# Batching the squared-norm matmuls per tile, with the ring of squares extended into the scan history buffer

A Trainium2 kernel in raw Bass, reviewed for correctness before it was run.

## The reference

~~~python
import numpy as np
import jax
import jax.numpy as jnp
def _softmax(x, axis=-1):
    return jax.nn.softmax(x, axis=axis)
def _gelu(x):
    return jax.nn.gelu(x, approximate=True)
def _silu(x):
    return jax.nn.silu(x)
def _sigmoid(x):
    return jax.nn.sigmoid(x)
def _layernorm(x, axis=-1, eps=1e-05):
    m = jnp.mean(x, axis=axis, keepdims=True)
    v = jnp.var(x, axis=axis, keepdims=True)
    return (x - m) / jnp.sqrt(v + eps)
def _scatter_add(tgt, idx, src, axis=0):
    return tgt.at[idx].add(src)
def _segment_sum(src, seg, n):
    return jax.ops.segment_sum(src, seg, n)
kernel_name = 'mk_seq_preln_d1_jaxref_r8_647397'
def setup_inputs(seed: int=0):
    np.random.seed(seed)
    _w = jnp.asarray
    def _L0_attn_setup():
        import jax, jax.numpy as jnp
        import numpy as np
        D_MODEL = 128
        EXPAND = 2
        D_INNER = EXPAND * D_MODEL
        D_HEAD = 64
        N_HEADS = D_INNER // D_HEAD
        D_STATE = 128
        D_CONV = 4
        PARAM_DIM = 1
        BC_DIM = N_HEADS * 4 * D_STATE
        IN_DIM = 2 * D_INNER + N_HEADS * PARAM_DIM + BC_DIM
        DT_MIN, DT_MAX = (0.0001, 0.1)
        THETA_BOUND = float(np.pi)
        K_MAX = 0.5
        EPS = 1e-08
        def _l2norm(t):
            return t / jnp.sqrt(jnp.sum(t * t, axis=-1, keepdims=True) + EPS)
        key = jax.random.key(seed)
        ks = jax.random.split(key, 9)
        x = jax.random.normal(ks[0], (2, 256, D_MODEL), jnp.float32)
        W_in = jax.random.normal(ks[1], (IN_DIM, D_MODEL), jnp.float32) / np.sqrt(D_MODEL)
        dw_weight = jax.random.normal(ks[2], (D_INNER, D_CONV), jnp.float32) / np.sqrt(D_CONV)
        dw_bias = jax.random.uniform(ks[3], (D_INNER,), jnp.float32, -0.5, 0.5)
        W_out = jax.random.normal(ks[4], (D_MODEL, D_INNER), jnp.float32) / np.sqrt(D_INNER)
        skip = jnp.ones((D_INNER,), jnp.float32)
        dt_bias = jax.random.normal(ks[5], (N_HEADS,), jnp.float32) * 0.5
        theta_raw = jax.random.normal(ks[6], (N_HEADS, D_STATE), jnp.float32)
        k_raw = jax.random.normal(ks[7], (N_HEADS, D_STATE), jnp.float32)
        return dict(x=x, W_in=W_in, dw_weight=dw_weight, dw_bias=dw_bias, W_out=W_out, skip=skip, dt_bias=dt_bias, theta_raw=theta_raw, k_raw=k_raw)
    _L0_attn_in = _L0_attn_setup()
    def _L0_ffn_setup():
        import jax, jax.numpy as jnp
        import numpy as np
        D = 128
        H = 256
        E = 8
        TOP_K = 2
        N_SHARED = 1
        B, S = (2, 128)
        key = jax.random.key(seed)
        ks = jax.random.split(key, 12)
        sc = 0.02
        return {'hidden': jax.random.normal(ks[0], (B, S, D), jnp.float32), 'router_w': jax.random.normal(ks[1], (D, E), jnp.float32) * sc, 'router_b': jnp.zeros((E,), jnp.float32), 'sw1': jax.random.normal(ks[2], (D, H), jnp.float32) * sc, 'sb1': jnp.zeros((H,), jnp.float32), 'sw2': jax.random.normal(ks[3], (H, D), jnp.float32) * sc, 'sb2': jnp.zeros((D,), jnp.float32), 'rw1': jax.random.normal(ks[4], (E, D, H), jnp.float32) * sc, 'rb1': jnp.zeros((E, H), jnp.float32), 'rw2': jax.random.normal(ks[5], (E, H, D), jnp.float32) * sc, 'rb2': jnp.zeros((E, D), jnp.float32)}
    _L0_ffn_in = _L0_ffn_setup()
    _d = {'L0_attn_x': _L0_attn_in['x'], 'L0_attn_W_in': _L0_attn_in['W_in'], 'L0_attn_dw_weight': _L0_attn_in['dw_weight'], 'L0_attn_dw_bias': _L0_attn_in['dw_bias'], 'L0_attn_W_out': _L0_attn_in['W_out'], 'L0_attn_skip': _L0_attn_in['skip'], 'L0_attn_dt_bias': _L0_attn_in['dt_bias'], 'L0_attn_theta_raw': _L0_attn_in['theta_raw'], 'L0_attn_k_raw': _L0_attn_in['k_raw'], 'L0_ffn_router_w': _L0_ffn_in['router_w'], 'L0_ffn_router_b': _L0_ffn_in['router_b'], 'L0_ffn_sw1': _L0_ffn_in['sw1'], 'L0_ffn_sb1': _L0_ffn_in['sb1'], 'L0_ffn_sw2': _L0_ffn_in['sw2'], 'L0_ffn_sb2': _L0_ffn_in['sb2'], 'L0_ffn_rw1': _L0_ffn_in['rw1'], 'L0_ffn_rb1': _L0_ffn_in['rb1'], 'L0_ffn_rw2': _L0_ffn_in['rw2'], 'L0_ffn_rb2': _L0_ffn_in['rb2']}
    _x0 = _d['L0_attn_x']
    _d['L0_attn_x'] = jax.random.normal(jax.random.fold_in(jax.random.key(seed), 1), (1, 2048, 128), dtype=_x0.dtype)
    del _x0
    return _d
def reference(L0_attn_x, L0_attn_W_in, L0_attn_dw_weight, L0_attn_dw_bias, L0_attn_W_out, L0_attn_skip, L0_attn_dt_bias, L0_attn_theta_raw, L0_attn_k_raw, L0_ffn_router_w, L0_ffn_router_b, L0_ffn_sw1, L0_ffn_sb1, L0_ffn_sw2, L0_ffn_sb2, L0_ffn_rw1, L0_ffn_rb1, L0_ffn_rw2, L0_ffn_rb2):
    def _L0_attn_ref(x, W_in, dw_weight, dw_bias, W_out, skip, dt_bias, theta_raw, k_raw):
        import jax, jax.numpy as jnp
        import numpy as np
        D_MODEL = 128
        EXPAND = 2
        D_INNER = EXPAND * D_MODEL
        D_HEAD = 64
        N_HEADS = D_INNER // D_HEAD
        D_STATE = 128
        D_CONV = 4
        PARAM_DIM = 1
        BC_DIM = N_HEADS * 4 * D_STATE
        IN_DIM = 2 * D_INNER + N_HEADS * PARAM_DIM + BC_DIM
        DT_MIN, DT_MAX = (0.0001, 0.1)
        THETA_BOUND = float(np.pi)
        K_MAX = 0.5
        EPS = 1e-08
        def _l2norm(t):
            return t / jnp.sqrt(jnp.sum(t * t, axis=-1, keepdims=True) + EPS)
        B, L, _ = x.shape
        proj = x @ W_in.T
        z, xc, dt_raw, bc = jnp.split(proj, [D_INNER, 2 * D_INNER, 2 * D_INNER + N_HEADS], axis=-1)
        xc = jnp.pad(xc.transpose(0, 2, 1), ((0, 0), (0, 0), (D_CONV - 1, 0)))
        xc = jax.lax.conv_general_dilated(xc, dw_weight[:, None, :], (1,), 'VALID', feature_group_count=D_INNER)
        u = jax.nn.silu(xc + dw_bias[None, :, None]).transpose(0, 2, 1)
        u = u.reshape(B, L, N_HEADS, D_HEAD)
        dt = jnp.clip(jax.nn.softplus(dt_raw + dt_bias), DT_MIN, DT_MAX)
        bc = bc.reshape(B, L, N_HEADS, 2, 2 * D_STATE)
        Bm = _l2norm(bc[..., 0, :])
        Cm = _l2norm(bc[..., 1, :])
        By, Bv = (Bm[..., :D_STATE], Bm[..., D_STATE:])
        Cy, Cv = (Cm[..., :D_STATE], Cm[..., D_STATE:])
        theta = THETA_BOUND * jax.nn.sigmoid(theta_raw)
        A = theta * theta
        kdamp = K_MAX * jax.nn.sigmoid(k_raw)
        def step(carry, inp):
            y, v = carry
            u_t, dt_t, By_t, Bv_t, Cy_t, Cv_t = inp
            dt4 = dt_t[:, :, None, None]
            denom = 1.0 + dt_t[:, :, None] * kdamp + dt_t[:, :, None] ** 2 * A
            v = (v - dt4 * A[None, :, None, :] * y + dt4 * u_t[..., None] * Bv_t[:, :, None, :]) / denom[:, :, None, :]
            y = y + dt4 * v + dt4 * u_t[..., None] * By_t[:, :, None, :]
            o = jnp.einsum('bhpn,bhn->bhp', y, Cy_t) + jnp.einsum('bhpn,bhn->bhp', v, Cv_t)
            return ((y, v), o)
        init = (jnp.zeros((B, N_HEADS, D_HEAD, D_STATE), x.dtype), jnp.zeros((B, N_HEADS, D_HEAD, D_STATE), x.dtype))
        xs = (u.transpose(1, 0, 2, 3), dt.transpose(1, 0, 2), By.transpose(1, 0, 2, 3), Bv.transpose(1, 0, 2, 3), Cy.transpose(1, 0, 2, 3), Cv.transpose(1, 0, 2, 3))
        _, o = jax.lax.scan(step, init, xs)
        o = o.transpose(1, 0, 2, 3).reshape(B, L, D_INNER)
        y_inner = o + skip * u.reshape(B, L, D_INNER)
        out = y_inner * jax.nn.silu(z) @ W_out.T
        return out
    def _L0_ffn_ref(hidden, router_w, router_b, sw1, sb1, sw2, sb2, rw1, rb1, rw2, rb2):
        import jax, jax.numpy as jnp
        import numpy as np
        D = 128
        H = 256
        E = 8
        TOP_K = 2
        N_SHARED = 1
        B, S = (2, 128)
        b, s, d = hidden.shape
        T = b * s
        flat = hidden.reshape(T, d)
        router_logits = flat @ router_w + router_b
        router_probs = jax.nn.softmax(router_logits, axis=-1)
        topk_probs, topk_idx = jax.lax.top_k(router_probs, TOP_K)
        weights = jnp.zeros_like(router_probs).at[jnp.arange(T)[:, None], topk_idx].add(topk_probs)
        sh = jax.nn.gelu(flat @ sw1 + sb1, approximate=False)
        shared_out = (sh @ sw2 + sb2) / N_SHARED
        h1 = jax.nn.gelu(jnp.einsum('td,edh->teh', flat, rw1) + rb1[None], approximate=False)
        expert_out = jnp.einsum('teh,ehd->ted', h1, rw2) + rb2[None]
        mixed = jnp.einsum('ted,te->td', expert_out, weights)
        return (shared_out + mixed).reshape(b, s, d)
    x = L0_attn_x
    x = x + _L0_attn_ref(_layernorm(x, axis=-1), L0_attn_W_in, L0_attn_dw_weight, L0_attn_dw_bias, L0_attn_W_out, L0_attn_skip, L0_attn_dt_bias, L0_attn_theta_raw, L0_attn_k_raw)
    x = x + _L0_ffn_ref(_layernorm(x, axis=-1), L0_ffn_router_w, L0_ffn_router_b, L0_ffn_sw1, L0_ffn_sb1, L0_ffn_sw2, L0_ffn_sb2, L0_ffn_rw1, L0_ffn_rb1, L0_ffn_rw2, L0_ffn_rb2)
    return x
_drawn_inputs = setup_inputs
def setup_inputs(seed=0):
    import zlib
    import numpy as np
    out = dict(_drawn_inputs(seed))
    spreads = {'L0_attn_skip': (1.0, 0.2),
     'L0_ffn_router_b': (0.0, 0.678),
     'L0_ffn_sb1': (0.0, 0.556),
     'L0_ffn_sb2': (0.0, 0.1),
     'L0_ffn_rb1': (0.0, 0.8),
     'L0_ffn_rb2': (0.0, 0.375)}
    factors = {'L0_attn_dt_bias': 8.0,
     'L0_attn_theta_raw': 4.536,
     'L0_attn_k_raw': 8.0,
     'L0_ffn_router_w': 2.856,
     'L0_ffn_rw1': 7.074,
     'L0_ffn_rw2': 6.306,
     'L0_ffn_sw1': 3.096}
    for name, (base, spread) in spreads.items():
        noise = np.random.default_rng([zlib.crc32(name.encode()), seed]).standard_normal(out[name].shape)
        drawn = base * np.exp(spread * noise) if base else spread * noise
        out[name] = jnp.asarray(drawn.astype(out[name].dtype))
    for name, factor in factors.items():
        out[name] = (out[name] * factor).astype(out[name].dtype)
    return out
~~~

## The kernel before

This version passed the check below.

Parts that the change does not touch are left out, as marked.

~~~python
from contextlib import ExitStack
import concourse.bass as bass
from concourse import mybir
F32 = mybir.dt.float32
ALU = mybir.AluOpType
ACT = mybir.ActivationFunctionType
AX = mybir.AxisListType
T, DM = 2048, 128
NH, HD, NS = 4, 64, 128
DI = NH * HD
TAPS = 4
NE, NX, HF = 8, 9, 256
TS = 128
GT = 4
NT, NG = T // TS, T // (TS * GT)
KP = GT * NH
GC = GT * TS
SL = TS + 1
MID = TS // 2
PC = KP * SL
DT_MIN, DT_MAX = 1e-4, 0.1
E_MAX = 0.11
PI = 3.141592653589793
K_MAX = 0.5
EPS_LN, EPS_L2 = 1e-5, 1e-8
HALO = TAPS - 1
COL_Z, COL_U, COL_DT, COL_BC = 0, DI, 2 * DI, 2 * DI + NH
DS = MID // 2
SKIP_SLOT, EXPERT_SLOT, EXPERT_SLOTS, FILL_SLOT = 8, 9, 6, 43
MAT_OPS = 14
ROUTER_STAGES = 8
STEP_OPS = 2 * DS
ST = 4 * KP * 2
RING, CHUNK = 16, 8
CHUNKS = DS // CHUNK
CONV_AFTER = ((0, 3), (1, 6), (2, 8), (3, 8))
FILLS = ((0, 16), (16, 8), (24, 8))
FILL_OPS = 8 * len(FILLS)
PRODUCTS, NORMS, NORMS_C, TAIL, TAIL_T, OUT = 1, 2, 4, 4, 6, 7
MASK, UBAR, GATES, TILE_OUT, STATE_SUM, STATE = 2, 3, 5, 6, 7, 3
MID_STEPS = KP + OUT + 1
L_U, L_Z, L_US = KP + 4, KP + 4, KP + 6
P_FIRST = (KP + 1, KP + 2)
F_INV, F_BETA, F_DEN, F_ALPHA = KP + 2, KP + 3, KP + 3, KP + 4
(F_STATS, F_XN, F_XNT, F_LOGITS, F_EXP, F_LOG1P, F_ROWS, F_BCAST, F_LOG, F_SCAN, F_CENTRE) = (
    1, 2, 3, 5, 6, 7, 8, 9, 13, 15, 17)
def due(g, k, lag):
    c, r = divmod(k - lag - (NH - 1), NH)
    return [GT * g + c] if r == 0 and 0 <= c < GT else []
def view(t, offset, *dims):
    full = t[:]
    return bass.AP(tensor=full.tensor, offset=full.offset + offset,
                   ap=[list(full.ap[0])] + [[s, n] for s, n in dims])
def build(nc, x, w_inT, dw_wT, dw_bT, w_outT, skipT_in, dt_bias, theta_rawT, k_rawT,
          router_w, router_b, sw1, sb1T, sw2, sb2, rw1, rb1T, rw2, rb2, out):
    ctx = ExitStack()
    with ctx:
        def sb(name, *shape, dtype=F32):
            return ctx.enter_context(nc.sbuf_tensor(name, list(shape), dtype))
        def sem(name):
            return ctx.enter_context(nc.semaphore(name))
# ... lines 62 to 79 left out
        causal = sb("causal", TS, TS)
        ones = sb("ones", 128, 1)
        eps_l2 = sb("eps_l2", 128, 1)
        mhalf = sb("mhalf", 128, 8)
# ... lines 84 to 90 left out
        lx = sb("lx", 128, KP)
        le = sb("le", 128, KP)
        lp = [sb(f"lp{i}", 128, KP) for i in range(2)]
        dtts = [sb(f"dtt{i}", 128, KP) for i in range(2)]
        dtr = sb("dtr", KP, TS)
        lden = sb("lden", NS, PC)
        de = sb("de", NS, 2 * PC)
        ab = sb("ab", NS, 2 * PC)
        DTN, LCS = 1, PC
        szT = sb("szT", 128, 2, GC)
        uT = sb("uT", 128, 2, GC)
        us = sb("us", 128, GT, DI)
        pr = sb("pr", NS, 4 * PC)
        hist = sb("hist", NS, RING * ST)
        start = sb("start", NS, ST)
        tp = sb("tp", NS, 2 * ST)
        tf = [sb(f"tf{i}", 128, GT * NE * NE) for i in range(2)]
        sqs = sb("sqs", NS, 2 * 4 * TS)
        sq = [sqs[:, i * 4 * TS:(i + 1) * 4 * TS].rearrange("p (j t) -> p j t", j=4)
              for i in range(2)]
        mm = [sb(f"mm{i}", NS, 4, 2, TS) for i in range(2)]
        big = sb("big", 128, 16 * 2 * TS)
        part = lambda i: big[:, i * 2 * TS:(i + 1) * 2 * TS].rearrange("p (i t) -> p i t", i=2)
        wt = [part(i) for i in range(8)]
        vt = [sb(f"vt{i}", NS, 2, TS) for i in range(2)]
        vts = [part(8 + i) for i in range(8)]
        gtm = sb("gtm", TS, 8 * TS)
        gts = [gtm[:, i * TS:(i + 1) * TS] for i in range(8)]
        rrow = sb("rrow", 128, 2, TS)
        nsq = sb("nsq", 128, 2, NH)
        rinv = sb("rinv", 128, 2, NH)
        rcb = sb("rcb", 128, 2, TS)
        gate = [sb(f"gate{i}", 128, 2, TS) for i in range(2)]
        rts = sb("rts", 128, 2, 2, NS)
        du = sb("du", 128, NH)
        ub = [sb(f"ub{i}", 128, DI) for i in range(2)]
        xi = [sb(f"xi{i}", NS, 2, DI) for i in range(2)]
        zz = sb("zz", NS, 2, DI)
# ... lines 129 to 147 left out
        w9T = sb("w9T", NX, GC)
        hh = [t[:].rearrange("p (i t) -> p i t", i=2) for t in (gtm, sqs)]
        def bank(name):
            return ctx.enter_context(nc.psum_tensor(name, [128, 512], F32))
        BC = [bank("BC0"), bank("BC1")]
        GG = bank("GG")
        VT = bank("VT")
        RR = bank("RR")
        OO = bank("OO")
        YY = [RR, OO]
        HB = [bank("HB0"), bank("HB1")]
        ld_x = [sem(f"ld_x{g}") for g in range(NG)]
        ld_s, ld_u, ld_w, ld_f, st_out = sem("ld_s"), sem("ld_u"), sem("ld_w"), sem("ld_f"), sem("st_out")
        cst, cst_g, prep, prep_a = sem("cst"), sem("cst_g"), sem("prep"), sem("prep_a")
        taps_done = sem("taps_done")
        ln_var, ln_rstd, ln_xn = sem("ln_var"), sem("ln_rstd"), sem("ln_xn")
        h_ready, h_free = sem("h_ready"), sem("h_free")
        dt_e, dt_exp, dt_done = sem("dt_e"), sem("dt_exp"), sem("dt_done")
        den_done, ln_den, lcum, de_done, ab_done = (sem(s) for s in
                                                    ("den_done", "ln_den", "lcum", "de_done", "ab_done"))
        skip_done = sem("skip_done")
        inv_done = sem("inv_done")
        tr_done, x_done = sem("tr_done"), sem("x_done")
        scan_done, inv_den, beta_done = sem("scan_done"), sem("inv_den"), sem("beta_done")
        mat_p, mat_d, mat_e, step, conv, fill = (sem(s) for s in ("mat_p", "mat_d", "mat_e", "step", "conv", "fill"))
        bc_ready, sq_done, vc_done, mul_done, wv_done = (sem(s) for s in
            ("bc_ready", "sq_done", "vc_done", "mul_done", "wv_done"))
        gv_done, gm_done, vt_done, row_done, ub_done, gate_done = (sem(s) for s in
            ("gv_done", "gm_done", "vt_done", "row_done", "ub_done", "gate_done"))
        r_done, tail_done, rts_done, rt_done, z_done, y1_done, y3_done, op_done, x2_done, xi_done = (sem(s) for s in
            ("r_done", "tail_done", "rts_done", "rt_done", "z_done", "y1_done", "y3_done", "op_done", "x2_done",
             "xi_done"))
        router_d = sem("router_d")
        lg_c, el_done, w9_done, y_ready, acc = (sem(s) for s in ("lg_c", "el_done", "w9_done", "y_ready", "acc"))
        dve_chain, pool_chain = sem("dve_chain"), sem("pool_chain")
        def coef2(f, kind, second):
            slot = MID + 1 + second if f else MID - second
            return view(ab, kind * PC + slot, (SL, KP), (2 if f else -2, DS))
        c1 = lambda f, second: coef2(f, 1 - f, second)
        c2 = lambda f, second: coef2(f, f, second)
        def entry(f, row, operand):
            comp = lambda role: f if role == "x" else 1 - f
            return view(big, ((2 * f + comp(operand)) * 2 + comp(row)) * DS * KP, (DS, KP), (1, DS))
        scr = lambda f, i: view(mm[f], i * DS * KP, (DS, KP), (1, DS))
        scr_x = lambda f: view(hist, f * DS * KP, (DS, KP), (1, DS))
        def fill_part(fill_op, scratch, i0, n, part):
            row = lambda f, comp, out: view(pr, comp * 2 * PC + (MID + 2 * i0 + out if f else MID - 2 * i0 - out),
                                            (SL, 2 * KP), (2 if f else -2, n))
            coef = lambda f, kind: view(ab, kind * PC + (MID + 1 + 2 * i0 if f else MID - 2 * i0),
                                        (SL, KP), (0, 2), (2 if f else -2, n))
            tmp = lambda f: view(scratch[f], 0, (n, 2 * KP), (1, n))
            what, f = divmod(part, 2)
            if what == 0:
# ... lines 201 to 213 left out
        USE = {}
        def plan(*name):
            USE[name] = len(USE)
        def plan_early(g, k):
            if k == F_XNT:
# ... lines 219 to 230 left out
        for g in range(NG):
            for k in range(MID_STEPS):
                for tile in due(g, k, NORMS):
                    plan("norms", tile)
                for tile in due(g, k, NORMS_C):
                    plan("normsC", tile)
                if g + 1 < NG:
# ... lines 238 to 248 left out
            for e in range(NX):
# ... lines 250 to 252 left out
                plan("hidden", g, e, 1)
        h_read_of = lambda *name: USE[name] + 1
        @block.sync
        def _(sp):
# ... lines 257 to 292 left out
        LD_S, LD_U, LD_W, LD_F = 3 * 16, 2 * 16, 4 * 16, 11 * 16
        @block.tensor
        def _(pe):
# ... lines 296 to 374 left out
            def expert_out(g, e):
# ... lines 376 to 381 left out
                for c in range(GT):
                    for i in range(2):
                        last = pe.matmul(yb[:, c * TS:(c + 1) * TS], h[:, i, c * TS:(c + 1) * TS], w2[:, e, i, :],
                                         start=(i == 0), stop=(i == 1 and e != NE))
                    if e == NE:
                        last = pe.matmul(yb[:, c * TS:(c + 1) * TS], w9T[:, c * TS:(c + 1) * TS], b2[:],
                                         start=False, stop=True)
                last.then_inc(y_ready, 1)
            def proj(q):
                g, k = divmod(q, KP)
                c, h = divmod(k, NH)
                if q >= 2:
                    pe.wait_ge(mul_done, q - 1)
                b = BC[q % 2]
                xt = xnTs[g % 2][:, HALO + c * TS:HALO + (c + 1) * TS]
                for j in range(4):
                    col = COL_BC + h * 4 * NS + (0, 2, 1, 3)[j] * NS
                    last = pe.matmul(b[:, j * TS:(j + 1) * TS], winT[:, col:col + NS], xt, start=True, stop=True)
                last.then_inc(bc_ready, 1)
            def norms(q):
                h = q % NH
                tile = q // NH
                if q:
                    pe.wait_ge(vt_done, q)
                if h == 0 and tile:
                    pe.wait_ge(row_done, tile)
                pe.wait_ge(sq_done, q + 1)
                for i in range(2):
                    pe.matmul(VT[32 * h:32 * h + 1, 2 * TS:4 * TS], ones[:], sq[q % 2][:, 2 * i:2 * i + 2, :],
                              start=(i == 0), stop=(i == 1))
            def gv(q):
                v, w = vt[q % 2], wt[q % 8]
                pe.wait_ge(wv_done, q + 1)
                if q:
                    pe.wait_ge(gm_done, q)
                for i in range(2):
                    pe.matmul(GG[:, 0:TS], v[:, i, :], w[:, i, :], start=(i == 0), stop=(i == 1))
                for i in range(2):
                    last = pe.transpose(VT[:, TS * i:TS * (1 + i)], v[:, i, :], ident[:])
                last.then_inc(gv_done, 1)
            def norms_back(tile):
                pe.wait_ge(row_done, tile + 1)
                hb = h_bank("norms", tile)
                for i in range(2):
                    last = pe.transpose(hb[:, i * TS:(i + 1) * TS], rrow[:, i, :], ident[:])
                last.then_inc(h_ready, 1)
            def norms_C(tile):
                pe.wait_ge(inv_done, tile + 1)
                hb = h_bank("normsC", tile)
                for h in range(NH):
                    last = pe.matmul(hb[h % 2 * HD:(h % 2 + 1) * HD, h // 2 * TS:(h // 2 + 1) * TS],
                                     rinv[:, 1, h:h + 1].broadcast_to([128, HD]), ident[:], start=True, stop=True)
                last.then_inc(h_ready, 1)
            def tail(tile):
                pe.wait_ge(ub_done, tile + 1)
                pe.wait_ge(vt_done, NH * (tile + 1))
                if tile:
                    pe.wait_ge(z_done, tile)
                    pe.wait_ge(acc, GT * NX * (tile // GT))
                u = ub[tile % 2]
                head = lambda h: slice(h * HD, (h + 1) * HD)
                rows = lambda h: slice((h % 2) * HD, (h % 2 + 1) * HD)
                for h in range(NH):
                    last = pe.matmul(RR[rows(h), (h // 2) * 2 * NS:(h // 2 + 1) * 2 * NS], u[:, head(h)],
                                     vts[(NH * tile + h) % 8], start=True, stop=True)
                last.then_inc(r_done, 1)
                pe.wait_ge(gm_done, NH * (tile + 1))
                pe.wait_ge(xi_done, tile + 1)
                if tile:
# ... lines 451 to 481 left out
                    front_late(0, what, i)
            pe.wait_ge(ld_f, LD_F)
            for q in range(2):
                proj(q)
            for g in range(NG):
                for k in range(MID_STEPS):
                    for tile in due(g, k, OUT):
                        op(tile)
                    if 2 <= k + 1 < KP:
                        proj(KP * g + k + 1)
                    if g + 1 < NG and k in P_FIRST:
                        proj(KP * (g + 1) + P_FIRST.index(k))
                    for tile in due(g, k, NORMS):
                        norms_back(tile)
                    for tile in due(g, k, NORMS_C):
                        norms_C(tile)
                    for tile in due(g, k, TAIL):
                        tail(tile)
                    if 0 <= k - PRODUCTS < KP:
                        norms(KP * g + k - PRODUCTS)
                    for tile in due(g, k, TAIL_T):
                        tail_T(tile)
                    if 0 <= k - PRODUCTS < KP:
                        gv(KP * g + k - PRODUCTS)
                    if g + 1 < NG:
                        front_early(g + 1, k)
                        for what, at in (("u", L_U), ("z", L_Z), ("us", L_US)):
                            if k == at:
                                front_late(g + 1, what, 0)
                if g + 1 < NG:
                    front_late(g + 1, "u", 1)
                    front_late(g + 1, "z", 1)
                norm_T(LN2, g)
                router(g)
                if g + 1 < NG:
                    front_late(g + 1, "us", 1)
                for e in range(NX):
                    if e == NE:
# ... lines 520 to 525 left out
        def _(act):
            uses = [0]
            def h_read(*name):
# ... lines 529 to 532 left out
                return HB[n % 2]
            by_tile = lambda t: t.rearrange("p (c t) -> p c t", c=GT)
            def front_early(g, k):
                if k == F_XNT:
# ... lines 537 to 551 left out
                if 0 <= k - F_BCAST < NH:
                    h = k - F_BCAST
                    hb = h_read("bcast", g, h)
                    if h == 0 and g:
                        act.wait_ge(de_done, g)
                        act.wait_ge(fill, FILL_OPS * g)
                    head = lambda t, o: view(t, o + h * SL, (NH * SL, GT), (1, TS))
                    act.activation(head(lden, 1), by_tile(hb[:]), ACT.Identity,
                                   bias=kvec[:, h:h + 1], scale=avec[:, h:h + 1])
# ... lines 561 to 571 left out
            def front_late(g, what, i):
                hb = h_read(what, g, i)
                tiles = slice(i * 2 * TS, (i + 1) * 2 * TS)
                by_half = lambda t: t[:].rearrange("p (j t) -> p j t", j=2)
                before = GT * (g - 1) + 2 * (i + 1)
                if what == "u":
# ... lines 578 to 581 left out
                if what == "z":
                    if g:
                        act.wait_ge(gate_done, before)
                    last = act.activation(szT[:, :, tiles], by_half(hb), ACT.Silu)
                if what == "us":
                    if g:
                        act.wait_ge(ub_done, before)
                    last = act.activation(us[:, 2 * i:2 * i + 2, :], hb[:].rearrange("p (c d) -> p c d", c=2), ACT.Copy)
                last.then_inc(h_free, 1)
            def convert(g, n):
                act.wait_ge(step, STEP_OPS * g + 2 * CHUNK * (n + 1))
                if g and n == 0:
                    act.wait_ge(mul_done, KP * g)
                    act.wait_ge(tr_done, g)
                for f in range(2):
                    slot = MID + (2 * CHUNK * n + 2 if f else -2 * CHUNK * n - 2)
                    last = act.activation(view(pr, slot, (SL, 4 * KP), (2 if f else -2, CHUNK)),
                                          view(hist, n * CHUNK % RING * ST + f * 4 * KP, (1, 4 * KP), (ST, CHUNK)),
                                          ACT.Copy)
                last.then_inc(conv, 1)
            def pair(q):
                act.wait_ge(bc_ready, q + 1)
                if q and q % KP == 0:
                    act.wait_ge(y_ready, NX * (q // KP))
                b = BC[q % 2]
                if q >= 2:
                    act.wait_ge(gv_done, q - 1)
                act.activation(sq[q % 2], b[:].rearrange("p (j t) -> p j t", j=4), ACT.Square).then_inc(sq_done, 1)
            def vt_copy(q):
                act.wait_ge(gv_done, q + 1)
                if q >= 8:
                    act.wait_ge(tail_done, (q - 8) // NH + 1)
                act.activation(vts[q % 8][:], VT[:, 0:2 * TS].rearrange("p (i n) -> p i n", i=2), ACT.Copy)\
                    .then_inc(vt_done, 1)
                if q % NH == NH - 1:
                    tile = q // NH
                    if tile:
                        act.wait_ge(h_free, h_read_of("norms", tile - 1))
                    act.activation(rrow[:], VT[:, 2 * TS:4 * TS].rearrange("p (j t) -> p j t", j=2), ACT.Copy)\
                        .then_inc(row_done, 1)
            def norms_copy(tile):
                hb = h_read("norms", tile)
                if tile:
                    act.wait_ge(inv_done, tile)
                act.activation(nsq[:], view(hb, 0, (TS, 2), (32, NH)), ACT.Identity, bias=eps_l2[:]).then_inc(h_free, 1)
            def norms_C_copy(tile):
                hb = h_read("normsC", tile)
                if tile:
                    act.wait_ge(gate_done, tile)
                act.activation(rcb[:], hb[:, 0:2 * TS].rearrange("p (i t) -> p i t", i=2), ACT.Copy)\
                    .then_inc(h_free, 1)
            def rts_copy(tile):
                act.wait_ge(r_done, tile + 1)
                if tile:
                    act.wait_ge(rt_done, tile)
# ... lines 637 to 653 left out
            def gelus(g, e):
                n = g * NX + e
                for i in range(2):
                    hb = h_read("hidden", g, e, i)
                    if i == 0 and n >= 2:
                        act.wait_ge(y_ready, n - 1)
                    act.activation(hh[n % 2][:, i, :], hb[:], ACT.Gelu, bias=b1[:, e, i:i + 1]).then_inc(h_free, 1)
# ... lines 661 to 674 left out
            for g in range(NG):
                for k in range(MID_STEPS):
                    if k < KP:
                        pair(KP * g + k)
                    for tile in due(g, k - 1, NORMS):
                        norms_copy(tile)
                    for tile in due(g, k - 1, NORMS_C):
                        norms_C_copy(tile)
                    for tile in due(g, k - 1, TAIL):
                        rts_copy(tile)
                    if g + 1 < NG:
                        front_early(g + 1, k - 1)
                        for what, at in (("u", L_U), ("z", L_Z), ("us", L_US)):
                            if k - 1 == at:
                                front_late(g + 1, what, 0)
                    if 0 <= k - PRODUCTS < KP:
                        vt_copy(KP * g + k - PRODUCTS)
                    if g + 1 < NG:
                        if k == F_INV:
# ... lines 694 to 703 left out
                for e in range(NX):
# ... lines 705 to 709 left out
                    for n, last in CONV_AFTER:
                        if g + 1 < NG and e == last:
                            convert(g + 1, n)
        @block.vector
        def _(dve):
# ... lines 715 to 744 left out
            def front_early(g, k):
# ... lines 746 to 755 left out
                if k == F_LOG1P:
# ... lines 757 to 763 left out
                    if g >= 2:
                        dve.wait_ge(ub_done, GT * (g - 1))
                    dve.tensor_scalar(dtts[g % 2][:], lp[0][:], DT_MIN, DT_MAX, ALU.max, ALU.min).then_inc(dt_done, 1)
                if k == F_BCAST and g:
                    dve.wait_ge(de_done, g)
                    dve.memset(view(lden, 0, (SL, KP), (1, 1)), 0.0)
                if 1 <= k - F_BCAST < 1 + NH:
                    h = k - F_BCAST - 1
                    dve.wait_ge(h_free, h_read_of("bcast", g, h))
                    head = lambda t, o: view(t, o + h * SL, (NH * SL, GT), (1, TS))
                    dve.tensor_tensor(head(lden, 1), head(lden, 1), head(ab, DTN), ALU.mult).then_inc(den_done, 1)
                if 0 <= k - F_SCAN < F_CENTRE - F_SCAN:
                    dve.wait_ge(ln_den, g + 1)
                    n = KP // (F_CENTRE - F_SCAN)
                    for j in range((k - F_SCAN) * n, (k - F_SCAN + 1) * n):
                        last = dve.tensor_tensor_scan(ab[:, LCS + j * SL:LCS + (j + 1) * SL],
                                                      ones[:].broadcast_to([128, SL]), lden[:, j * SL:(j + 1) * SL],
                                                      0.0, ALU.mult, ALU.add)
                    if k == F_CENTRE - 1:
# ... lines 783 to 804 left out
                if issued[0]:
                    dve.wait_ge(step, issued[0])
                dve.tensor_tensor(*args).then_inc(step, 1)
                issued[0] += 1
            def identity_states():
                for op in range(2):
                    for col in range(2):
                        one = 1.0 if op == col else 0.0
                        dve.memset(view(start, 2 * KP * op + col, (4 * KP, 2), (2, KP)), one)
                        last = dve.memset(view(pr, W0 * op + SL * col + MID, (2 * SL, KP), (1, 1)), one)
                return last
            def matrices(g, part):
                def after(n):
                    dve.wait_ge(mat_d, MAT_OPS * g + n)
                if part == 0:
                    dve.wait_ge(ab_done, g + 1)
                    if g:
                        dve.wait_ge(wv_done, KP * g)
                    for f in range(2):
                        dve.tensor_tensor(scr(f, 0), c1(f, 0), c2(f, 0), ALU.mult).then_inc(mat_d, 1)
                    dve.tensor_tensor(scr_x(1), c1(1, 1), c2(1, 0), ALU.mult).then_inc(mat_d, 1)
                if part == 1:
                    for f in range(2):
                        after(1 + f)
                        dve.tensor_scalar(scr(f, 1), scr(f, 0), -1.0, 1.0, ALU.mult, ALU.add).then_inc(mat_d, 1)
                    after(3)
                    dve.tensor_scalar(entry(1, "x", "x"), scr_x(1), -1.0, 1.0, ALU.mult, ALU.add).then_inc(mat_d, 1)
                    for f in range(2):
                        after(4 + f)
                        dve.tensor_tensor(scr(f, 0), c1(f, 1), scr(f, 1), ALU.mult).then_inc(mat_d, 1)
                    after(6)
                    dve.tensor_tensor(scr_x(1), c2(1, 1), entry(1, "x", "x"), ALU.mult).then_inc(mat_d, 1)
                if part == 2:
                    for f in range(2):
                        after(7 + f)
                        dve.scalar_tensor_tensor(out=entry(f, "x", "v"), in0=scr(f, 0), scalar=-1.0, in1=c1(f, 0),
                                                 op0=ALU.mult, op1=ALU.subtract).then_inc(mat_d, 1)
# ... lines 842 to 852 left out
            def step_products(i):
                now = (i - 1) % RING * ST if i else 0
                step_op(view(tp, 0, (2 * KP, 8), (1, 2 * KP)), view(big, i, (DS, 8 * KP), (0, 2)),
                        view(hist if i else start, now, (2 * KP, 4), (0, 2), (1, 2 * KP)), ALU.mult)
            def step_sums(g, i):
                if i >= RING and i % CHUNK == 0:
                    dve.wait_ge(conv, CHUNKS * g + (i - RING) // CHUNK + 1)
                step_op(view(hist, i % RING * ST, (4 * KP, 2), (1, 4 * KP)),
                        view(tp, 0, (8 * KP, 2), (1, 4 * KP)),
                        view(tp, 4 * KP, (8 * KP, 2), (1, 4 * KP)), ALU.add)
# ... lines 863 to 876 left out
            def pair(q):
                o = (q % KP) * SL
                dve.wait_ge(sq_done, q + 1)
                v = view(BC[q % 2], 2 * TS, (TS, 2), (1, TS))
                dve.tensor_tensor(v, v, view(de, o, (PC + 1, 2), (1, TS)), ALU.mult).then_inc(vc_done, 1)
            def causal_g(q):
                dve.wait_ge(gv_done, q + 1)
                if q >= 8:
                    dve.wait_ge(tail_done, (q - 8) // NH + 1)
                dve.tensor_tensor(gts[q % 8], GG[:, 0:TS], causal[:], ALU.mult).then_inc(gm_done, 1)
            def products(q):
                o = (q % KP) * 2 * SL
# ... lines 889 to 902 left out
            def state(tile):
                k = NH * (tile % GT)
                dve.wait_ge(tr_done, tile // GT + 1)
                dve.wait_ge(z_done, tile)
                pick = lambda col: view(tr, col * 2 * KP + k, (KP, 2), (1, NH), (0, HD))
                full = lambda t: t[:].rearrange("p i (h d) -> p i h d", h=NH)
                dve.tensor_tensor(full(x1), pick(0), view(zz, 0, (0, 2), (HD, NH), (1, HD)), ALU.mult)
                dve.tensor_tensor(full(x2), pick(1), view(zz, DI, (0, 2), (HD, NH), (1, HD)), ALU.mult)\
# ... lines 911 to 913 left out
            def tile_out(tile):
                dve.wait_ge(tail_done, tile + 1)
                dve.wait_ge(gate_done, tile + 1)
                if tile >= 2:
                    dve.wait_ge(y3_done, tile - 1)
# ... lines 919 to 941 left out
            def router_stage(g, stage):
# ... lines 943 to 945 left out
                li = view(lg, 0, (NE, GT), (1, NE), (0, NE))
                flat = lambda t: t.rearrange("p c e j -> p c (e j)")
                if stage == 0:
                    dve.tensor_tensor(cmp, lj, li, ALU.is_gt)
# ... lines 950 to 971 left out
            def add_expert(g, e, c):
                n = g * NX + e
                if c == 0:
                    dve.wait_ge(y_ready, n + 1)
                if e == 0 and c == 0:
                    dve.wait_ge(w9_done, g + 1)
                yb = YY[n % 2]
# ... lines 979 to 983 left out
            def between(g, slot):
                if g and slot < ROUTER_STAGES:
                    router_stage(g - 1, slot)
                if slot == SKIP_SLOT:
                    skip_gate(g)
                e, c = divmod(slot - EXPERT_SLOT, EXPERT_SLOTS)
                if g and 0 <= e < NX and c < GT:
                    add_expert(g - 1, e, c)
                n, late = divmod(slot - FILL_SLOT, EXPERT_SLOTS)
                if 0 <= n < 4 and late < 2:
                    if n == 0 and late == 0:
                        dve.wait_ge(conv, CHUNKS * g + FILLS[0][1] // CHUNK)
                    fill_part(fill_op, mm, *FILLS[0], 2 * n + late)
            dve.memset(ones[:], 1.0)
            dve.memset(mhalf[:], -0.5)
            dve.memset(eps_l2[:], EPS_L2)
            dve.memset(xnTs[0][:, 0:HALO], 0.0)
            dve.memset(VT[:], 1.0)
            identity_states()
            dve.memset(view(lden, 0, (SL, KP), (1, 1)), 0.0).then_inc(cst, 1)
# ... lines 1004 to 1023 left out
            for g in range(NG):
# ... lines 1025 to 1034 left out
                for k in range(MID_STEPS):
                    for tile in due(g, k, STATE_SUM):
                        if tile % GT < GT - 1:
                            state_sum(tile)
                    if k < KP:
                        pair(KP * g + k)
                    for tile in due(g, k, OUT):
                        residual(tile)
                    for tile in due(g, k, TILE_OUT):
                        tile_out(tile)
                    if 0 <= k - MASK < KP:
                        causal_g(KP * g + k - MASK)
                    if k < KP:
                        products(KP * g + k)
                    for tile in due(g, k, STATE):
                        if tile:
                            state(tile)
                    for tile in due(g, k, TILE_OUT):
                        add_skip(tile)
                    if g + 1 < NG:
# ... lines 1055 to 1076 left out
        def _(pool):
# ... lines 1078 to 1087 left out
            def crossings(g):
# ... lines 1089 to 1095 left out
                link(pool.tensor_tensor(ew[:], edge[:, 2:4, 0:KP], view(d, 0, (0, 2), (SL, KP)), ALU.mult))
                first = lambda o: view(p, o, (0, 2), (2 * SL, KP))
                y = edge[:, 0:2, 0:KP]
                pool.tensor_tensor(tra[:, 0], first(W0 + SL), y, ALU.mult)
                pool.tensor_tensor(tra[:, 1], first(SL), ew[:], ALU.mult)
                pool.tensor_tensor(tra[:, 2], first(0), ew[:], ALU.mult)
                link(pool.tensor_tensor(tra[:, 3], first(W0), y, ALU.mult))
                pool.tensor_tensor(tr[:, :, 0, :], tra[:, 0], tra[:, 1], ALU.subtract)
                pool.tensor_tensor(tr[:, :, 1, :], tra[:, 2], tra[:, 3], ALU.subtract).then_inc(tr_done, 1)
            def wv(q):
                pool.wait_ge(mul_done, q + 1)
                if q >= 8:
                    pool.wait_ge(tail_done, (q - 8) // NH + 1)
                m = mm[q % 2]
                pool.tensor_tensor(wt[q % 8][:], m[:, 0], m[:, 3], ALU.add)
                if q >= 2:
                    pool.wait_ge(gv_done, q - 1)
                pool.tensor_tensor(vt[q % 2][:], view(m, 5 * TS, (-3 * TS, 2), (1, TS)),
                                   view(m, 3 * TS, (TS, 2), (1, TS)), ALU.subtract).then_inc(wv_done, 1)
            def matrices(g):
                pool.wait_ge(ab_done, g + 1)
                link(pool.tensor_tensor(scr_x(0), c1(0, 1), c2(0, 0), ALU.mult))
                link(pool.tensor_scalar(entry(0, "x", "x"), scr_x(0), -1.0, 1.0, ALU.mult, ALU.add))
                link(pool.tensor_tensor(scr_x(0), c2(0, 1), entry(0, "x", "x"), ALU.mult))
                pool.tensor_tensor(entry(0, "v", "x"), c2(0, 0), scr_x(0), ALU.add).then_inc(mat_p, 1)
            def ubar(tile):
                g, c = divmod(tile, GT)
                pool.wait_ge(h_free, h_read_of("norms", tile))
                pool.tensor_tensor(rinv[:].rearrange("p i h -> p (i h)"), nsq[:].rearrange("p i h -> p (i h)"),
                                   mhalf[:], ALU.pow).then_inc(inv_done, 1)
                pool.wait_ge(inv_done, tile + 1)
                link(pool.tensor_tensor(du[:], rinv[:, 0, :], dtts[g % 2][:, NH * c:NH * c + NH], ALU.mult))
                if tile >= 2:
                    pool.wait_ge(tail_done, tile - 1)
                pool.tensor_tensor(ub[tile % 2][:].rearrange("p (h d) -> p h d", h=NH),
                                   us[:, c, :].rearrange("p (h d) -> p h d", h=NH),
                                   view(du, 0, (1, NH), (0, HD)), ALU.mult).then_inc(ub_done, 1)
            def gates(tile):
                c = tile % GT
                pool.wait_ge(h_free, h_read_of("normsC", tile))
                if tile >= 2:
                    pool.wait_ge(y1_done, tile - 1)
                pool.tensor_tensor(gate[tile % 2][:], rcb[:], szT[:, :, c * TS:(c + 1) * TS], ALU.mult)\
                    .then_inc(gate_done, 1)
            pool.memset(xi[0][:], 0.0).then_inc(xi_done, 1)
            pool.memset(edge[:], 0.0)
# ... lines 1142 to 1154 left out
            for g in range(NG):
                for k in range(MID_STEPS):
                    for tile in due(g, k, UBAR):
                        ubar(tile)
                    for tile in due(g, k, GATES):
                        gates(tile)
                    if k == 1:
                        crossings(g)
                    if k < KP:
                        wv(KP * g + k)
                    if g + 1 < NG and k == F_STATS:
                        rstd_of(ln_index(LN1, g + 1))
                if g + 1 < NG:
                    matrices(g + 1)
                rstd_of(ln_index(LN2, g))
def kernel(**inputs):
# ... lines 1171 to 1173 left out
    a = {n.split("_", 1)[1]: np.asarray(v) for n, v in inputs.items()}
    hidden_cols = lambda v: v.reshape(-1, 2, 128).transpose(2, 0, 1)
    laid = {
        "x": a["attn_x"], "w_inT": a["attn_W_in"].T, "dw_wT": a["attn_dw_weight"].T,
# ... lines 1178 to 1186 left out
    for name, v in laid.items():
        v = np.ascontiguousarray(v)
        arrays[f"in_{name}"] = v
        args[name] = nc.dram_tensor(f"in_{name}", v.shape, mybir.dt.from_np(v.dtype), kind="ExternalInput").ap()
    args["out"] = nc.dram_tensor("out_0", (1, T, DM), F32, kind="ExternalOutput").ap()
# ... lines 1192 to 1195 left out
~~~

## The change

The sums of squares for the B and C norms are now computed once per tile for all four heads, instead of once per head between the transposes. The eight small matmuls run back to back, with neighbouring ones in different column groups of the array. To keep a tile's squares alive, the ring grows from two slots to five, and the three new slots lie in `hist`, which is idle during the middle loop. A new semaphore, `norm_done`, releases the slots and guards the later reuse of `hist`.

~~~diff
--- before.py
+++ after.py
@@ -105,10 +105,11 @@
         start = sb("start", NS, ST)
         tp = sb("tp", NS, 2 * ST)
         tf = [sb(f"tf{i}", 128, GT * NE * NE) for i in range(2)]
         sqs = sb("sqs", NS, 2 * 4 * TS)
-        sq = [sqs[:, i * 4 * TS:(i + 1) * 4 * TS].rearrange("p (j t) -> p j t", j=4)
-              for i in range(2)]
+        squares = lambda t, i: t[:, i * 4 * TS:(i + 1) * 4 * TS].rearrange("p (j t) -> p j t", j=4)
+        sq = [squares(sqs, 0), squares(sqs, 1), squares(hist, 0), squares(hist, 1), squares(hist, 2)]
+        NSQ = len(sq)
         mm = [sb(f"mm{i}", NS, 4, 2, TS) for i in range(2)]
         big = sb("big", 128, 16 * 2 * TS)
         part = lambda i: big[:, i * 2 * TS:(i + 1) * 2 * TS].rearrange("p (i t) -> p i t", i=2)
         wt = [part(i) for i in range(8)]
@@ -171,10 +172,10 @@
         scan_done, inv_den, beta_done = sem("scan_done"), sem("inv_den"), sem("beta_done")
         mat_p, mat_d, mat_e, step, conv, fill = (sem(s) for s in ("mat_p", "mat_d", "mat_e", "step", "conv", "fill"))
         bc_ready, sq_done, vc_done, mul_done, wv_done = (sem(s) for s in
             ("bc_ready", "sq_done", "vc_done", "mul_done", "wv_done"))
-        gv_done, gm_done, vt_done, row_done, ub_done, gate_done = (sem(s) for s in
-            ("gv_done", "gm_done", "vt_done", "row_done", "ub_done", "gate_done"))
+        gv_done, gm_done, vt_done, norm_done, row_done, ub_done, gate_done = (sem(s) for s in
+            ("gv_done", "gm_done", "vt_done", "norm_done", "row_done", "ub_done", "gate_done"))
         r_done, tail_done, rts_done, rt_done, z_done, y1_done, y3_done, op_done, x2_done, xi_done = (sem(s) for s in
             ("r_done", "tail_done", "rts_done", "rt_done", "z_done", "y1_done", "y3_done", "op_done", "x2_done",
              "xi_done"))
         router_d = sem("router_d")
@@ -397,26 +398,28 @@
                 for j in range(4):
                     col = COL_BC + h * 4 * NS + (0, 2, 1, 3)[j] * NS
                     last = pe.matmul(b[:, j * TS:(j + 1) * TS], winT[:, col:col + NS], xt, start=True, stop=True)
                 last.then_inc(bc_ready, 1)
-            def norms(q):
-                h = q % NH
-                tile = q // NH
-                if q:
-                    pe.wait_ge(vt_done, q)
-                if h == 0 and tile:
+            def norms(tile):
+                q = NH * tile
+                pe.wait_ge(vt_done, q + NH - 1)
+                if tile:
                     pe.wait_ge(row_done, tile)
-                pe.wait_ge(sq_done, q + 1)
+                pe.wait_ge(sq_done, q + NH)
                 for i in range(2):
-                    pe.matmul(VT[32 * h:32 * h + 1, 2 * TS:4 * TS], ones[:], sq[q % 2][:, 2 * i:2 * i + 2, :],
-                              start=(i == 0), stop=(i == 1))
+                    for h in range(NH):
+                        last = pe.matmul(VT[32 * h:32 * h + 1, 2 * TS:4 * TS], ones[:],
+                                         sq[(q + h) % NSQ][:, 2 * i:2 * i + 2, :], start=(i == 0), stop=(i == 1))
+                last.then_inc(norm_done, 1)
             def gv(q):
                 v, w = vt[q % 2], wt[q % 8]
                 pe.wait_ge(wv_done, q + 1)
                 if q:
                     pe.wait_ge(gm_done, q)
                 for i in range(2):
                     pe.matmul(GG[:, 0:TS], v[:, i, :], w[:, i, :], start=(i == 0), stop=(i == 1))
+                if q:
+                    pe.wait_ge(vt_done, q)
                 for i in range(2):
                     last = pe.transpose(VT[:, TS * i:TS * (1 + i)], v[:, i, :], ident[:])
                 last.then_inc(gv_done, 1)
             def norms_back(tile):
@@ -496,10 +499,10 @@
                     for tile in due(g, k, NORMS_C):
                         norms_C(tile)
                     for tile in due(g, k, TAIL):
                         tail(tile)
-                    if 0 <= k - PRODUCTS < KP:
-                        norms(KP * g + k - PRODUCTS)
+                    for tile in due(g, k, PRODUCTS):
+                        norms(tile)
                     for tile in due(g, k, TAIL_T):
                         tail_T(tile)
                     if 0 <= k - PRODUCTS < KP:
                         gv(KP * g + k - PRODUCTS)
@@ -603,19 +606,20 @@
                 act.wait_ge(bc_ready, q + 1)
                 if q and q % KP == 0:
                     act.wait_ge(y_ready, NX * (q // KP))
                 b = BC[q % 2]
-                if q >= 2:
-                    act.wait_ge(gv_done, q - 1)
-                act.activation(sq[q % 2], b[:].rearrange("p (j t) -> p j t", j=4), ACT.Square).then_inc(sq_done, 1)
+                if q >= NSQ:
+                    act.wait_ge(norm_done, (q - NSQ) // NH + 1)
+                act.activation(sq[q % NSQ], b[:].rearrange("p (j t) -> p j t", j=4), ACT.Square).then_inc(sq_done, 1)
             def vt_copy(q):
                 act.wait_ge(gv_done, q + 1)
                 if q >= 8:
                     act.wait_ge(tail_done, (q - 8) // NH + 1)
                 act.activation(vts[q % 8][:], VT[:, 0:2 * TS].rearrange("p (i n) -> p i n", i=2), ACT.Copy)\
                     .then_inc(vt_done, 1)
                 if q % NH == NH - 1:
                     tile = q // NH
+                    act.wait_ge(norm_done, tile + 1)
                     if tile:
                         act.wait_ge(h_free, h_read_of("norms", tile - 1))
                     act.activation(rrow[:], VT[:, 2 * TS:4 * TS].rearrange("p (j t) -> p j t", j=2), ACT.Copy)\
                         .then_inc(row_done, 1)
@@ -819,8 +823,9 @@
                 if part == 0:
                     dve.wait_ge(ab_done, g + 1)
                     if g:
                         dve.wait_ge(wv_done, KP * g)
+                        dve.wait_ge(norm_done, GT * g)
                     for f in range(2):
                         dve.tensor_tensor(scr(f, 0), c1(f, 0), c2(f, 0), ALU.mult).then_inc(mat_d, 1)
                     dve.tensor_tensor(scr_x(1), c1(1, 1), c2(1, 0), ALU.mult).then_inc(mat_d, 1)
                 if part == 1:
@@ -1113,8 +1118,10 @@
                 pool.tensor_tensor(vt[q % 2][:], view(m, 5 * TS, (-3 * TS, 2), (1, TS)),
                                    view(m, 3 * TS, (TS, 2), (1, TS)), ALU.subtract).then_inc(wv_done, 1)
             def matrices(g):
                 pool.wait_ge(ab_done, g + 1)
+                if g:
+                    pool.wait_ge(norm_done, GT * g)
                 link(pool.tensor_tensor(scr_x(0), c1(0, 1), c2(0, 0), ALU.mult))
                 link(pool.tensor_scalar(entry(0, "x", "x"), scr_x(0), -1.0, 1.0, ALU.mult, ALU.add))
                 link(pool.tensor_tensor(scr_x(0), c2(0, 1), entry(0, "x", "x"), ALU.mult))
                 pool.tensor_tensor(entry(0, "v", "x"), c2(0, 0), scr_x(0), ALU.add).then_inc(mat_p, 1)
~~~

## The check

The check is the build for the chip, then a run in the instruction-level simulator with its race detector on. The run must end, and the outputs must be finite and agree with the reference within bounds. The ways it can end:

A. it passes
B. a data race: two accesses to the same memory (SBUF, PSUM or DRAM) that nothing orders, a PSUM bank conflict among them
C. a semaphore race: a wait that different increments can meet, or an increment or clear that is not ordered with a wait and can change what the wait sees
D. deadlock or hang: instructions wait on each other for ever, whether the build finds the cycle, the simulator stops, or the run times out
E. NaN or inf turns up in an output or on the way
F. wrong values: finite, but they differ from the reference by more than the check allows
G. a read of memory that was never written or still holds another tile's data, or an access out of bounds
H. the build refuses the kernel: no space, an operand or instruction that the hardware rules do not allow, or a check of the builder such as low-precision accumulation
I. the chip stops the program with an error

## The review, before the run

**Ring of squares.** `NSQ` is 5. Each slot has 512 columns, so the `hist` slots cover columns 0–1535 of 2048. `pair(q)` writes slot `q % 5`, and `norms(tile)` reads `(4*tile + h) % 5`, so global numbering holds across groups.
- Reuse waits for `norm_done >= (q - 5)//4 + 1`, which is the tile of the slot's previous user. For example, `pair(8)` reuses q=3 and needs 1; `pair(9)` reuses q=4 and needs 2.
- `due(g, k, PRODUCTS)` fires at k = 4, 8, 12, 16. `pair(9)` at k=9 needs the norms of k=8, which need only `pair(7)` and `vt_copy(6)`. There is no cycle.

**The removed wait.** `pair(q)` no longer waits for `gv_done >= q-1`. `vt_copy(q-2)` already made that wait earlier in ACT's stream, so no transitive order is lost. DVE's `causal_g(q-2)` also waits for it before `products(q)`.

**VT bank.** PE writes it and ACT reads it, so the whole bank matters.
- `norms(tile)` waits for `vt_done >= 4*tile + 3`, the last copy before it, and for `row_done >= tile`.
- `gv(q)` now waits for `vt_done >= q` before its transposes. That alone does not cover the `rrow` copy, which follows `vt_copy(4t+3)`, so `gv(4t+4)` looks exposed.
- `norms_back(t)` closes this. It runs at k = 4c+5, before `gv(4t+4)` in the same trip, and waits for `row_done >= t + 1`. For c=3 it runs at k=17, before the next group's first `gv`.
- The row copy waits for `norm_done >= tile + 1`, and `gv(4t+3)` comes after those norms on PE.

**Accumulation bits.** The loop is now `i` outside and `h` inside, so four groups are open together in one bank. Their outputs start at partitions 0, 32, 64 and 96. The Trainium skill's "PSUM — Partial Sum Buffer" page says a start clears bits per bank and quadrant, so one head's start does not clear another's bits. No transpose falls between start and stop. The order of summation is unchanged.

**hist against the scan.**
- `scr_x(1)` on DVE and `scr_x(0)` on Pool write columns 0–1023. Both `matrices(g)` functions now wait for `norm_done >= GT*g`, meaning every tile of earlier groups. PE waited for `sq_done`, so ACT's writes are covered too. `step_sums` follows in DVE order.
- In the other direction, `convert(g, 3)` waits for `step >= 64*(g+1)`, so DVE has finished with `hist` before ACT starts the group's pairs.
- DVE's new wait needs norms at k=16, which need `vt_copy(14)`, `gv(14)` and `causal_g(13)`. That last one is issued at DVE k=15, before `products(15)`, which the existing `wv_done` wait already needs. No deadlock follows.

**sqs against hh.** `pair` keeps its `y_ready` wait at each group start. `gelus` reads hidden banks that PE fills after all norms, so `hh[1]` cannot overwrite live squares.

**Semaphores and shapes.** `norm_done` has one incrementer, once per tile, reaching 16. The name tuple and string tuple agree. Each matmul is still 128×1 by 256 columns into half a bank.

**Least trust.** `convert(g, 2)` reads `hist[0:1024]` on ACT, and `pair(17)` writes `hist[0:512]` on ACT with no semaphore between. `proj(17)` was issued in the previous group, so `bc_ready` does not help. For `pair(18)` to `pair(31)`, the order also goes through `mul_done` and the fills.

This is a write after a read on one engine, with two more convert instructions and `pair(16)` between. The skill's "PSUM — Partial Sum Buffer" page calls ScalarE's queue strict FIFO, so the read comes first. A detector that demands a semaphore even here would object. An alias of `hist`, or a fill scratch, in the omitted lines is the other unknown; `tf` has exactly the 256 columns an eight-step fill needs, which suggests that `hist` is not used.

A 76%, B 12%, C 1%, D 3%, E 1%, F 4%, G 1%, H 1%, I 1%.

Forecast: A

## The result

The version failed with a data race.

~~~text
RaceCondition: Single-core race (core 0)
WRITE(hist) without proper synchronization with prior op READ(hist) which is Activation instruction #131, but this WRITE is only synchronized with Activation instructions through #130.
Prior Instruction I-2873 : ACT Activation wait:S[step]>=112 out=[dt.float32@pr_set+30:[[8256, 128], [129, 64], [-2, 8]]] in=[dt.float32@hist_set:[[2048, 128], [1, 64], [128, 8]], 0, 1, 0] func=ActivationFunctionType.Copy 
Current Instruction I-2884 : ACT Activation wait:S[norm_done]>=4 out=[dt.float32@hist_set:[[2048, 128], [1, 512]]] in=[dt.float32@BC1_set:[[512, 128], [1, 512]], 0, 1, 0] func=ActivationFunctionType.Square  update:S[sq_done]++1
~~~

## The repair

A later version passed the same check. Against the failing version:

~~~diff
--- before.py
+++ after.py
@@ -603,18 +603,20 @@
                                           ACT.Copy)
                 last.then_inc(conv, 1)
             def pair(q):
                 act.wait_ge(bc_ready, q + 1)
                 if q and q % KP == 0:
                     act.wait_ge(y_ready, NX * (q // KP))
                 b = BC[q % 2]
                 if q >= NSQ:
                     act.wait_ge(norm_done, (q - NSQ) // NH + 1)
+                if q % KP == 0:
+                    act.wait_ge(conv, CHUNKS * (q // KP + 1))
                 act.activation(sq[q % NSQ], b[:].rearrange("p (j t) -> p j t", j=4), ACT.Square).then_inc(sq_done, 1)
             def vt_copy(q):
                 act.wait_ge(gv_done, q + 1)
                 if q >= 8:
                     act.wait_ge(tail_done, (q - 8) // NH + 1)
                 act.activation(vts[q % 8][:], VT[:, 0:2 * TS].rearrange("p (i n) -> p i n", i=2), ACT.Copy)\
                     .then_inc(vt_done, 1)
                 if q % NH == NH - 1:
                     tile = q // NH
~~~

## Why

**The fault.** `hist` gained a new writer. `sq` now holds `squares(hist, 0)` to `squares(hist, 2)`, so ACT's `pair` writes into a buffer that ACT's `convert` reads. No semaphore puts the last two converts of a group before the first pairs that follow them.

**The read.** It waits for `S[step]>=112`. `convert` waits for `STEP_OPS * g + 2 * CHUNK * (n + 1)`, which is 64g + 16(n + 1), so g = 1 and n = 2. The output offset agrees: 64 − 32 − 2 = 30, the f = 0 half, as in `pr_set+30`. The input starts at `n * CHUNK % RING * ST` = 0. It takes 64 columns of each of eight 128-column rows, so it lies within columns 0–959.

**The write.** It waits for `S[norm_done]>=4`, so (q − 5)//4 + 1 = 4 and q is 17 to 20. It reads `BC1` and writes `hist` columns 0–511, which is ring slot 2. Only q = 17 satisfies q % 5 = 2, so this is `pair(17)`.

**Why no wait covers it.**
- `norm_done >= 4` covers `norms(3)`, the PE reader of that slot's previous user, q = 12. It says nothing about `convert(1, 2)`.
- `bc_ready` comes from `proj(17)`. PE issues it at k = KP + 2 of group 0, ahead of that group's expert loop, in the last trip of which ACT issues the convert.
- `pair(16)` waits for `y_ready >= 9`. That probably orders ACT only after the last gelu, through PE. The message's "through #130", with the convert at #131, fits this. The waits of `expert_out` and the lines before the converts are left out, so it is an inference.

Between the two instructions there is therefore only program order on ACT, and the detector does not count it.

In the old version DVE and Pool wrote `hist` but ACT did not. DVE waits on `conv` in `step_sums` and before the first fill. The waits of the later fills are left out.

**Why q = 17 and not q = 2.** `proj(2)` runs inside the loop and waits for `mul_done`, so `pair(2)` is ordered after DVE's `products(0)`, and perhaps through it after the fills. The pairs projected ahead lack that path. In group 0 they are q = 0 and 1, which use `sqs`. In group 1 they are 16 and 17, and 17 is the first in `hist`. By the same arithmetic 32, 33, 48 and 49 also land in `hist` and look exposed; the tool reported only the one case.

**The repair.** The two lines that matter are `if q % KP == 0:` and `act.wait_ge(conv, CHUNKS * (q // KP + 1))`. At q = 16 ACT waits for `conv >= 8`, all four converts of each of groups 0 and 1. Every later pair of the group follows that wait on the same sequencer.

Only the f = 1 instruction of each convert increments `conv`. The run passes, so the detector takes completion of that one to cover the f = 0 read before it. The wait cannot block for ever, since ACT issues those converts earlier in its own stream.

This is a real ordering edge, not only a silenced report. Whether the chip needs it is a separate question.

**Not involved.** The repair leaves alone the new order of the `norms` matmuls, the `vt_done` wait in `gv`, the `norm_done` waits in both `matrices` functions and the reuse wait on `norm_done`. The version passed with all of them unchanged.

## On a chip

Harm looks unlikely, but nothing shown measures it: ScalarE's queue is strict FIFO, the hazard is a write after a read, and the visible code puts four ACT instructions between the two (the other three convert halves and `pair(16)`). The Trainium skill's "VectorE: DVE Perf Modes" page reports stale data on one engine without a semaphore only for a read after a write by the instruction just before, and says that one intervening DVE op removes it.

## The review in hindsight

The review named the exact pair and then chose another letter. "Least trust" states that `convert(g, 2)` reads `hist[0:1024]`, that `pair(17)` writes `hist[0:512]` "with no semaphore between", and that `proj(17)` is too early for `bc_ready` to help. The tool reported that pair of instructions.

The step that went wrong is "calls ScalarE's queue strict FIFO, so the read comes first". It took an argument about the hardware as the answer to what the race detector accepts. The next sentence, "A detector that demands a semaphore even here would object", was left as a 12% chance and not tested against the code.

The code points the other way. `step_op` issues `dve.wait_ge(step, issued[0])` against DVE's own counter before each step but the first. `matrices` uses `after(n)` on `mat_d`, which DVE itself increments. `ubar` waits for `inv_done` straight after Pool has incremented it. These are mostly reads after writes, yet in these places the kernel does not rely on program order within an engine. For a dependence with no such wait, B deserved the largest share.

The rest held: the ring arithmetic, the VT bank, the accumulation bits and the absence of deadlock all stand in the version that passed.

## What to carry to other kernels

When idle space in another buffer is borrowed, list every earlier reader of that buffer, including readers on the engine that now writes it, and find the semaphore that orders each one before the new write. In this run the detector did not count program order on ACT, even for a write after a read, so an engine may have to wait on its own semaphore. Work through the trips whose inputs were produced ahead of time first, because their ready semaphore can be older than the read that must be finished.
